# Soft-capped attention over neighbouring token tiles, then top-1 routed expert layer

A Trainium2 kernel in raw Bass, and a series of changes to it. Each change is traced through the code, then its result is given.

The kernel walks 32 token tiles of 128 rows, in pairs, through layer normalisation with modulation, query/key/value projection, soft-capped attention over a tile and the tile before it, an output projection, and routing to one of eight experts. Float32 operands are split into a high part, written by ACT, and a low remainder, mostly written by DVE, so that the PE can rebuild near-float32 products from several float32r passes. The PE takes turns over six PSUM banks through `take`, which waits on the semaphore recorded in `freed` for the bank's last reader. PE, ACT and DVE each run their own software-pipelined loop over `e`, and explicit semaphores counted per tile or per pair order the writers and readers across engines. Before the loops settle, the weights are split piece by piece, with `weights_h` counting high parts and `weights_l` counting low parts.

## The inputs

The reference program's inputs, by name, type and shape:

~~~text
L0_attn_x: float32 [4, 1024, 128]
L0_attn_Wq: float32 [1024, 128]
L0_attn_Wk: float32 [256, 128]
L0_attn_Wv: float32 [256, 128]
L0_attn_Wo: float32 [128, 1024]
L0_ffn_Wg: float32 [128, 8]
L0_ffn_W1: float32 [8, 128, 512]
L0_ffn_b1: float32 [8, 512]
L0_ffn_W2: float32 [8, 512, 128]
L0_ffn_b2: float32 [8, 128]
L0_c: float32 [4, 128]
L0_wmod: float32 [128, 768]
~~~

## The kernel

This version passes the check below. Parts that the changes do not touch are left out, as marked.

~~~python
from contextlib import ExitStack
import numpy as np
import concourse.bass as bass
from concourse import mybir
F32 = mybir.dt.float32
F32R = mybir.dt.float32r
BF16 = mybir.dt.bfloat16
I32 = mybir.dt.int32
U32 = mybir.dt.uint32
ALU = mybir.AluOpType
ACT = mybir.ActivationFunctionType
P = 128
BATCHES = 4
SEQ = 1024
HEADS, KV, D = 16, 4, 64
REP = HEADS // KV
SOFTCAP = 30.0
SCORE_SCALE = 1.0 / (D ** 0.5 * SOFTCAP)
EPS = 1e-5
EXPERTS, FF = 8, 512
FC = FF // P
TOKENS = BATCHES * SEQ
TILES = TOKENS // P
BATCH_TILES = SEQ // P
BLOCKS = TILES // 2
BT = 2 * P
CAP = TOKENS // EXPERTS
ST = CAP // P
HALF = P // 2
HALVES = (slice(0, HALF), slice(HALF, P))
ROW_H, ROW_G, ROW_X, ROW_ID, ROW = 0, P, 2 * P, 3 * P, 400
NO_TOKEN = 1 << 20
K_RING, T_RING, V_RING, VD_RING, P_RING, PM_RING, PAY_RING = 3, 2, 6, 4, 4, 3, 4
LAST = TILES - 1
def is_tile(t):
    return 0 <= t < TILES
def first(t):
    return t % BATCH_TILES == 0
def later_tiles(t):
    return t - (t + BATCH_TILES - 1) // BATCH_TILES
def pairs(t, h, a):
    return 4 * later_tiles(t) + 2 * h + a + 1
def build(nc, x, wq, wk, wv, wo, wg, w1, b1, w2, b2, c, wmod, out):
    sorted_rows = nc.dram_tensor("sorted_rows", [TOKENS, ROW], F32, kind="Internal").ap()
    mod_dram = nc.dram_tensor("mod_dram", [BATCHES, 4 * P], F32, kind="Internal").ap()
    ctx = ExitStack()
    with ctx:
        def sb(name, shape, dt=F32):
            return ctx.enter_context(nc.sbuf_tensor(name, shape, dt))
        def pb(name, shape):
            return ctx.enter_context(nc.psum_tensor(name, shape, F32))
        def sem(name):
            return ctx.enter_context(nc.semaphore(name))
        def sems(*names):
            return [sem(n) for n in names]
        x_sb = sb("x_sb", [P, TILES, P])
        T = sb("T", [P, T_RING, HEADS, BT], F32R)
        KH = sb("KH", [P, K_RING, KV, BT], F32R)
        KL = sb("KL", [P, K_RING, KV, BT], F32R)
        V = sb("V", [P, V_RING, KV * D])
        VD = sb("VD", [P, VD_RING, KV * D])
        PR = sb("PR", [P, P_RING, 2 * REP * P])
        PM = sb("PM", [P, PM_RING, 2 * REP * P])
        OU = sb("OU", [P, 4, REP * P])
        OH = sb("OH", [P, 2, 2, REP * P], F32R)
        OL = sb("OL", [P, 2, 2, REP * P], F32R)
        YT = sb("YT", [P, BT])
        SUMS = sb("SUMS", [P, REP * P])
        RS = sb("RS", [P, HEADS])
        RX = sb("RX", [P, HEADS, D])
        w_stage = sb("w_stage", [P, EXPERTS * FF])
        WqH, WqL = sb("WqH", [P, HEADS * D], F32R), sb("WqL", [P, HEADS * D], F32R)
        WkH, WkL = sb("WkH", [P, KV * D], F32R), sb("WkL", [P, KV * D], F32R)
        WvH, WvL = sb("WvH", [P, KV * D], F32R), sb("WvL", [P, KV * D], F32R)
        WoH, WoL = sb("WoH", [P, 2 * REP, P], F32R), sb("WoL", [P, 2 * REP, P], F32R)
        Wg = sb("Wg", [P, EXPERTS])
# ... lines 77 to 88 left out
        XN = sb("XN", [P, BT])
        XF = sb("XF", [P, BT])
        XH, XL = sb("XH", [P, 2, BT], F32R), sb("XL", [P, 2, BT], F32R)
# ... lines 92 to 95 left out
        PAY = sb("PAY", [P, PAY_RING, ROW])
# ... lines 97 to 117 left out
        for wide in (x_sb[:, :, :].rearrange("p a b -> p (a b)"), T[:, :, :, :].rearrange("p a b c -> p (a b c)").bitcast(F32),
                     KH[:, :, :, :].rearrange("p a b c -> p (a b c)").bitcast(F32)):
            for i in range(wide.shape[1] // (ST * ROW)):
                rows.append(wide[:, i * ST * ROW:(i + 1) * ST * ROW].rearrange("p (s r) -> p s r", r=ROW))
# ... lines 122 to 125 left out
        xTH, xTL = (KL[:, n, :, :].rearrange("p (a b) c -> p a (b c)", a=2) for n in range(2))
        w1H, w1L = (w[:, :].rearrange("p (n f) -> p n f", n=2) for w in (WqH, WqL))
        b2_row = V[:, 0:4, :].rearrange("p a (b n) -> p (a b) n", n=P)
        done_rows = [PM[:, 0, n * ST * P:(n + 1) * ST * P].rearrange("p (s d) -> p s d", s=ST) for n in range(2)]
# ... lines 130 to 140 left out
        consts, c_exped, c_plus, c_inverted, silu_done, columns_done, rows_done, mod_kept, sa_kept, ca_kept = sems(
            "consts", "c_exped", "c_plus", "c_inverted", "silu_done", "columns_done", "rows_done", "mod_kept", "sa_kept", "ca_kept")
        cb_kept, sign_done, size_done, gate_half, gates_kept, weights_h, weights_l = sems(
            "cb_kept", "sign_done", "size_done", "gate_half", "gates_kept", "weights_h", "weights_l")
        stats1_done, mv1_done, var1_done, rstd1_done, normed1, x_turned, xh_done, xf_done, xl_done = sems(
            "stats1_done", "mv1_done", "var1_done", "rstd1_done", "normed1", "x_turned", "xh_done", "xf_done", "xl_done")
# ... lines 147 to 149 left out
        q_low = [sem(f"q_low{g}") for g in range(KV)]
        k_high, k_twice, k_low, k_low_twice = ([sem(f"{n}{m}") for m in range(2)] for n in (
            "k_high", "k_twice", "k_low", "k_low_twice"))
        own_scored, before_scored, merged, tanhed, exped, masked, pv_done, o_kept = sems(
            "own_scored", "before_scored", "merged", "tanhed", "exped", "masked", "pv_done", "o_kept")
        summed, sums_kept, sums_turned, inverted, repeated, rs_turned, scaled, oh_done, ol_done = sems(
            "summed", "sums_kept", "sums_turned", "inverted", "repeated", "rs_turned", "scaled", "oh_done", "ol_done")
        wo_done, yT_kept, y_turned, ga_done, x1_done, stats2_done, mv2_done, var2_done, rstd2_done = sems(
            "wo_done", "yT_kept", "y_turned", "ga_done", "x1_done", "stats2_done", "mv2_done", "var2_done", "rstd2_done")
        n_done, m_done, h2_done, h2_turned, h2_kept, logits_done, l_kept, top_done, at_done, neg_done = sems(
            "n_done", "m_done", "h2_done", "h2_turned", "h2_kept", "logits_done", "l_kept", "top_done", "at_done", "neg_done")
        one_done, seen_done, e_done, gate_done, g_done, placed, loc_done, slot_done, over_done, slot_i_done, id_done = sems(
            "one_done", "seen_done", "e_done", "gate_done", "g_done", "placed", "loc_done", "slot_done", "over_done",
            "slot_i_done", "id_done")
        rows_turned, xTH_kept, xTL_kept, w1H_kept, w1L_kept, up_done, relu_done, down_done, b2_added, g_scaled, x_added = sems(
            "rows_turned", "xTH_kept", "xTL_kept", "w1H_kept", "w1L_kept", "up_done", "relu_done", "down_done", "b2_added",
            "g_scaled", "x_added")
        stage_q = w_stage[:, 0:HEADS * D]
        stage_k = w_stage[:, HEADS * D:(HEADS + KV) * D]
        stage_v = w_stage[:, (HEADS + KV) * D:(HEADS + 2 * KV) * D]
        stage_m = w_stage[:, (HEADS + 2 * KV) * D:(HEADS + 2 * KV) * D + 6 * P]
        stage_o = w_stage[:, EXPERTS * FF - HEADS * D:EXPERTS * FF].rearrange("p (i n) -> p i n", n=P)
        QH = HEADS * D // 2
        split = (
            (WkH[:, :], WkL[:, :], stage_k), (WqH[:, :QH], WqL[:, :QH], stage_q[:, :QH]), (WvH[:, :], WvL[:, :], stage_v),
            (WqH[:, QH:], WqL[:, QH:], stage_q[:, QH:]),
            (WoH[:, REP:, :], WoL[:, REP:, :], stage_o[:, REP:, :]), (WoH[:, :REP, :], WoL[:, :REP, :], stage_o[:, :REP, :]))
        SPLIT_K, SPLIT_Q0, SPLIT_V, SPLIT_Q1, SPLIT_O1, SPLIT_O0 = range(6)
        split_in = (wk_in, wq_in, wv_in, wq_in, wo_in, wo_in)
        CONSTS = 14
        turn_banks = [turns[:, n, :] for n in (0, 1)]
        up_banks = [own[:, 0, :], own[:, 1, :], turns[:, 2, :], turns[:, 3, :]]
        down_banks = [turns[:, n, :] for n in (4, 5)]
        bank = {}
        def program_sp(sp):
            x_v = x.rearrange("(b t p) d -> b p t d", t=BATCH_TILES, p=P)
            sp.dma_start(x_sb[:, 0:BATCH_TILES, :], x_v[0]).then_inc(x_in[0], 16)
            sp.dma_start(cT[:, :], c).then_inc(c_in, 16)
            sp.dma_start(stage_m, wmod).then_inc(wmod_in, 16)
            sp.dma_start(stage_k, wk).then_inc(wk_in, 16)
            sp.dma_start(stage_v, wv).then_inc(wv_in, 16)
            sp.dma_start(stage_q, wq).then_inc(wq_in, 16)
            for b in range(1, BATCHES):
                sp.dma_start(x_sb[:, b * BATCH_TILES:(b + 1) * BATCH_TILES, :], x_v[b]).then_inc(x_in[b], 16)
            wo_v = wo.rearrange("(p h r d) n -> h d p r n", p=2, h=2, r=REP)
            for h in range(2):
                for p in range(2):
                    sp.dma_start(stage_o[h * HALF:(h + 1) * HALF, p * REP:(p + 1) * REP, :], wo_v[h, :, p]).then_inc(wo_in, 16)
            sp.dma_start(Wg[:, :], wg).then_inc(rest_in, 16)
            sp.dma_start(b1_col[:, :, :], b1).then_inc(rest_in, 16)
            sp.wait_ge(consts, CONSTS)
# ... lines 201 to 206 left out
            sp.dma_start(mod[:, :, :, :].rearrange("p b j n -> p (b j n)"),
                         mod_dram.rearrange("b n -> (b n)").unsqueeze(0).to_broadcast([P, BATCHES * 4 * P])).then_inc(mod_in, 16)
            sp.wait_ge(weights_l, len(split))
            sp.wait_ge(columns_done, 1)
            sp.wait_ge(rows_done, 1)
# ... lines 212 to 234 left out
        def program_pe(pe):
            freed = [None] * 6
            place = [0]
            def take(*use):
                n = place[0]
                place[0] = (n + 1) % 6
                if freed[n] is not None:
                    pe.wait_ge(freed[n][0], freed[n][1])
                bank[use] = turns[:, n, :]
                return n, bank[use]
            def three_passes(dst, wh, wl, xh, xl):
                pe.matmul(dst, wh, xh, start=True, stop=False)
                pe.matmul(dst, wh, xl, start=False, stop=False)
                return pe.matmul(dst, wl, xh, start=False, stop=True)
# ... lines 249 to 255 left out
            def project_k(k):
                n, ps = take("k", k)
                pe.wait_ge(xl_done, k + 1)
                for c_ in range(2):
                    w = slice(c_ * P, (c_ + 1) * P)
                    last = three_passes(ps[:, c_ * BT:(c_ + 1) * BT], WkH[:, w], WkL[:, w], XH[:, k % 2, :], XL[:, k % 2, :])
                last.then_inc(k_projected, 1)
                freed[n] = k_low[0], k + 1
            def project_v(k):
                n, ps = take("v", k)
                for j in range(2):
                    tok, dst = slice(j * P, (j + 1) * P), ps[:, j * BT:(j + 1) * BT]
                    pe.matmul(dst, XH[:, k % 2, tok], WvH[:, :], start=True, stop=False)
                    pe.matmul(dst, XL[:, k % 2, tok], WvH[:, :], start=False, stop=False)
                    last = pe.matmul(dst, XH[:, k % 2, tok], WvL[:, :], start=False, stop=True)
                last.then_inc(v_projected, 1)
                freed[n] = v_kept, k + 1
            def project_q(k, g):
                n, ps = take("q", k, g)
                for a in range(2):
                    w = slice((2 * g + a) * P, (2 * g + a + 1) * P)
                    last = three_passes(ps[:, a * BT:(a + 1) * BT], WqH[:, w], WqL[:, w], XH[:, k % 2, :], XL[:, k % 2, :])
                last.then_inc(q_projected[g], 1)
                freed[n] = q_low[g], 2 * k + 2
            def score(dst, t, key_tile, g):
                q = T[:, t // 2 % T_RING, 4 * g:4 * g + 4, (t % 2) * P:(t % 2 + 1) * P]
                at = slice(key_tile % 2 * P, (key_tile % 2 + 1) * P)
                ring = key_tile // 2 % K_RING
                pe.matmul(dst, KH[:, ring, g, at], q, start=True, stop=False)
                return pe.matmul(dst, KL[:, ring, g, at], q, start=False, stop=True)
            def score_own(t, h):
                if t % 2 == 0 and h == 0:
                    for m in range(2):
                        pe.wait_ge(k_low_twice[m], t // 2 + 1)
                if 2 * t + h:
                    pe.wait_ge(tanhed, 2 * t + h)
                for a in range(2):
                    g = 2 * h + a
                    if t % 2 == 0:
                        pe.wait_ge(q_low[g], 2 * (t // 2) + 2)
                    score(own[:, a, :], t, t, g).then_inc(own_scored, 1)
# ... lines 297 to 331 left out
            def turn_sums(t):
                n, ps = take("turned sums", t)
                pe.wait_ge(sums_kept, t + 1)
                for r in range(REP):
                    last = pe.transpose(ps[:, r * P:(r + 1) * P], SUMS[:, r * P:(r + 1) * P], ident[:, :])
                last.then_inc(sums_turned, 1)
                freed[n] = inverted, t + 1
            def turn_rs(t, h):
                n, ps = take("rs", t, h)
                pe.wait_ge(repeated, t + 1)
                for r in range(REP):
                    i = 2 * (h * REP + r)
                    last = pe.transpose(ps[:, r * P:(r + 1) * P], RX[:, i:i + 2, :].rearrange("q a d -> q (a d)"), ident[:, :])
                last.then_inc(rs_turned, 1)
                freed[n] = scaled, 2 * t + h + 1
            def out_project(k):
                n, ps = take("wo", k)
                if k == 0:
                    pe.wait_ge(weights_l, SPLIT_O0 + 1)
                pe.wait_ge(ol_done, 4 * k + 4)
                y = ps[:, 0:BT]
# ... lines 353 to 360 left out
            def turn_y(t):
                n, ps = take("y", t)
                pe.wait_ge(yT_kept, t // 2 + 1)
                pe.transpose(ps[:, 0:P], YT[:, t % 2 * P:(t % 2 + 1) * P], ident[:, :]).then_inc(y_turned, 1)
                freed[n] = ga_done, t + 1
            def turn_h2(t):
                n, ps = take("h2", t)
                pe.wait_ge(h2_done, t + 1)
                pe.transpose(ps[:, 0:P], PAY[:, t % PAY_RING, ROW_H:ROW_H + P], ident[:, :]).then_inc(h2_turned, 1)
                freed[n] = h2_kept, t + 1
            def score_experts(t):
                n, ps = take("logits", t)
                pe.wait_ge(h2_kept, t + 1)
                pe.matmul(ps[:, 0:EXPERTS], h2T[:, :], Wg[:, :], start=True, stop=True).then_inc(logits_done, 1)
                freed[n] = l_kept, t + 1
# ... lines 376 to 386 left out
            for j in range(2):
                last = pe.matmul(ps[:, 4 * j:4 * j + BATCHES], stage_m[:, j * P:(j + 1) * P], siluT[:, :], start=True, stop=True)
            last.then_inc(columns_done, 1)
            freed[n] = ca_kept, 1
            n, ps = take("rows")
            pe.matmul(ps[0:BATCHES, :], siluT[:, :], stage_m[:, 2 * P:6 * P], start=True, stop=True).then_inc(rows_done, 1)
            freed[n] = mod_kept, 1
            pe.wait_ge(consts, CONSTS)
            for e in range(-2, TILES + 6, 2):
                if is_tile(e - 4):
                    out_project((e - 4) // 2)
                if is_tile(e - 2):
                    sums(e - 2)
                if is_tile(e - 1):
                    score_before(e - 1, 0)
                if is_tile(e - 4):
                    turn_y(e - 4)
                if is_tile(e - 5):
                    score_experts(e - 5)
                if is_tile(e - 2):
                    turn_sums(e - 2)
                if is_tile(e):
                    if e == 0:
                        pe.wait_ge(weights_l, SPLIT_Q1 + 1)
                    project_q(e // 2, 0)
                    project_v(e // 2)
                if is_tile(e - 2):
                    attend(e - 2, 1)
                    turn_rs(e - 2, 0)
                if is_tile(e - 1):
                    score_before(e - 1, 1)
                if is_tile(e - 2):
                    turn_rs(e - 2, 1)
                if is_tile(e):
                    project_q(e // 2, 3)
                if is_tile(e - 1):
                    score_own(e - 1, 1)
                if is_tile(e - 5):
                    count(e - 5)
                if is_tile(e):
                    project_q(e // 2, 2)
                if is_tile(e - 1):
                    attend(e - 1, 0)
                if is_tile(e + 2):
                    turn_x(e // 2 + 1)
                if is_tile(e - 4):
                    turn_h2(e - 4)
                if is_tile(e):
                    score_own(e, 0)
                if is_tile(e - 1):
                    sums(e - 1)
                if is_tile(e) and not first(e):
                    score_before(e, 0)
                if is_tile(e - 3):
                    turn_y(e - 3)
                if is_tile(e - 4):
                    score_experts(e - 4)
                if is_tile(e - 1):
                    turn_sums(e - 1)
                    attend(e - 1, 1)
                    turn_rs(e - 1, 0)
                if is_tile(e) and not first(e):
                    score_before(e, 1)
                if is_tile(e - 1):
                    turn_rs(e - 1, 1)
                if is_tile(e + 2):
                    if e == -2:
                        pe.wait_ge(weights_l, SPLIT_Q0 + 1)
                    project_k(e // 2 + 1)
                if is_tile(e):
                    score_own(e, 1)
                if is_tile(e - 4):
                    count(e - 4)
                if is_tile(e + 2):
                    project_q(e // 2 + 1, 1)
                if is_tile(e):
                    attend(e, 0)
                if is_tile(e - 3):
                    turn_h2(e - 3)
                if is_tile(e):
                    score_own(e + 1, 0)
            for n in range(6):
                pe.wait_ge(freed[n][0], freed[n][1])
            pe.wait_ge(tanhed, 2 * TILES)
            def turn_rows(e):
                pe.wait_ge(rows_in[e], 16)
                if e >= 2:
                    pe.wait_ge(xTL_kept, e - 1)
                for s in range(ST):
                    last = pe.transpose(turn_banks[e % 2][:, s * P:(s + 1) * P], rows[e][:, s, ROW_H:ROW_H + P], ident[:, :])
                last.then_inc(rows_turned, 1)
# ... lines 478 to 504 left out
            down(EXPERTS - 2)
            up(EXPERTS - 1)
            down(EXPERTS - 1)
        def program_act(act):
            def split_high(i):
                act.wait_ge(split_in[i], 64 if i in (SPLIT_O0, SPLIT_O1) else 16)
                act.activation(split[i][0], split[i][2], ACT.Copy).then_inc(weights_h, 1)
            def high_x(k):
                b = 2 * k // BATCH_TILES
                act.wait_ge(x_turned, k + 1)
                if k == 0:
                    act.wait_ge(ca_kept, 1)
                if k >= 2:
                    act.wait_ge(v_projected, k - 1)
                    act.wait_ge(k_projected, k - 1)
                    for g in range(KV):
                        act.wait_ge(q_projected[g], k - 1)
                act.activation(XH[:, k % 2, :], bank["x", k][:, 0:BT], ACT.Identity, bias=sa_col[:, b:b + 1],
                               scale=ca_col[:, b:b + 1]).then_inc(xh_done, 1)
            def keep_k(k, m, half, done):
                act.wait_ge(k_projected, k + 1)
                if k >= 3:
                    act.wait_ge(own_scored, 4 * (2 * k - 4) + 4)
                act.activation(KH[half, k % K_RING, m::2, :], bank["k", k][HALVES[m], :].rearrange("p (c n) -> p c n", c=2),
                               ACT.Copy).then_inc(done, 1)
            def keep_v(k):
                act.wait_ge(v_projected, k + 1)
                if k >= 3:
                    act.wait_ge(pv_done, 2 * (2 * k - 4) + 2)
                r = 2 * k % V_RING
                act.activation(V[:, r:r + 2, :], bank["v", k].rearrange("p (t n) -> p t n", t=2), ACT.Copy).then_inc(v_kept, 1)
            def keep_q(k, g, odd):
                act.wait_ge(q_projected[g], k + 1)
                if k >= 2:
                    act.wait_ge(own_scored, 4 * (2 * k - 3) + 4)
                act.activation(T[HALVES[odd], k % T_RING, 4 * g + odd:4 * g + 4:2, :],
                               bank["q", k, g][HALVES[odd], :].rearrange("p (c n) -> p c n", c=2), ACT.Copy).then_inc(q_high[g], 1)
            def weigh(t, h):
                u = 2 * t + h
                if first(t):
                    act.wait_ge(own_scored, 4 * t + 2 * h + 2)
                else:
                    act.wait_ge(merged, pairs(t, h, 1))
                if t >= 2:
                    act.wait_ge(pv_done, u - 3)
                    act.wait_ge(summed, t - 1)
                    act.wait_ge(masked, u - 3)
                pr = PR[:, u % P_RING, :]
                act.activation(pr, own[:, :, :].rearrange("p a n -> p (a n)"), ACT.Tanh, scale=SCORE_SCALE).then_inc(tanhed, 1)
            def expose(t, h):
                u = 2 * t + h
                pr = PR[:, u % P_RING, :]
                act.wait_ge(tanhed, u + 1)
                act.activation(pr, pr, ACT.Exp, scale=SOFTCAP).then_inc(exped, 1)
            def keep_o(t, h):
                u = 2 * t + h
                act.wait_ge(pv_done, u + 1)
                if t >= 2:
                    act.wait_ge(oh_done, u - 3)
                    act.wait_ge(ol_done, u - 3)
                act.activation(OU[:, u % 4, :], bank["pv", t, h], ACT.Copy).then_inc(o_kept, 1)
            def keep_sums(t):
                act.wait_ge(summed, t + 1)
                if t:
                    act.wait_ge(sums_turned, t)
                act.activation(SUMS[:, :], bank["sums", t], ACT.Copy).then_inc(sums_kept, 1)
            def high_o(t, h):
                u = 2 * t + h
                act.wait_ge(scaled, u + 1)
                if t >= 2:
                    act.wait_ge(wo_done, t // 2)
                act.activation(OH[:, t % 2, h, :], OU[:, u % 4, :], ACT.Copy).then_inc(oh_done, 1)
            def keep_y(k):
                act.wait_ge(wo_done, k + 1)
                if k:
                    act.wait_ge(y_turned, 2 * k)
                else:
                    act.wait_ge(consts, CONSTS)
                act.activation(YT[:, :], bank["wo", k][:, 0:BT], ACT.Copy).then_inc(yT_kept, 1)
            def keep_h2(t):
                act.wait_ge(h2_turned, t + 1)
                if t:
                    act.wait_ge(logits_done, t)
                act.activation(h2T[:, :], bank["h2", t][:, 0:P], ACT.Copy).then_inc(h2_kept, 1)
            def exp_gate(t):
                act.wait_ge(neg_done, t + 1)
                if t:
                    act.wait_ge(e_done, t)
                act.activation(e8[:, :], logits[:, t, :], ACT.Exp, bias=neg_top[:, t:t + 1],
                               accum_out=e_sum[:, t:t + 1]).then_inc(e_done, 1)
            act.wait_ge(c_in, 16)
            act.activation(c_e[:, :], cT[:, :], ACT.Exp, scale=-1.0).then_inc(c_exped, 1)
            split_high(SPLIT_K)
            split_high(SPLIT_Q0)
            split_high(SPLIT_V)
            split_high(SPLIT_Q1)
            act.wait_ge(rows_done, 1)
            act.activation(mod4_flat, bank["rows",][0:BATCHES, :], ACT.Copy).then_inc(mod_kept, 1)
            for e in range(-2, TILES + 6, 2):
                k = e // 2
                if is_tile(e):
                    keep_k(k, 1, HALVES[1], k_high[1])
                    keep_k(k, 0, HALVES[0], k_high[0])
                    keep_k(k, 0, HALVES[1], k_twice[0])
                if is_tile(e - 5):
                    keep_h2(e - 5)
                if is_tile(e):
                    keep_q(k, 1, 0)
                    keep_q(k, 1, 1)
                if is_tile(e - 4):
                    keep_y(k - 2)
                if is_tile(e - 2):
                    keep_o(e - 2, 0)
                    keep_sums(e - 2)
                if is_tile(e - 6):
                    exp_gate(e - 6)
                if is_tile(e):
                    keep_q(k, 0, 0)
                    keep_q(k, 0, 1)
# ... lines 624 to 659 left out
                if is_tile(e + 2):
                    keep_k(k + 1, 1, HALVES[0], k_twice[1])
                if is_tile(e - 1):
                    high_o(e - 1, 1)
# ... lines 664 to 666 left out
                if e == 0:
                    split_high(SPLIT_O1)
                    split_high(SPLIT_O0)
            def split_w1(e):
                if e >= 2:
                    act.wait_ge(up_done, FC * (e - 1))
                act.activation(w1H[:, e % 2, :], w1_sb[:, e, :], ACT.Copy).then_inc(w1H_kept, 1)
            def high_rows(e):
                act.wait_ge(rows_turned, e + 1)
                if e >= 2:
                    act.wait_ge(up_done, FC * (e - 1))
                act.activation(xTH[:, e % 2, :], turn_banks[e % 2], ACT.Copy).then_inc(xTH_kept, 1)
# ... lines 679 to 697 left out
        def program_dve(dve):
            def split_low(i):
                dve.wait_ge(weights_h, i + 1)
                dve.tensor_tensor(split[i][1], split[i][2], split[i][0].bitcast(F32), ALU.subtract).then_inc(weights_l, 1)
            def measure1(t):
                dve.wait_ge(x_in[t // BATCH_TILES], 16)
                if t >= 2:
                    dve.wait_ge(mv1_done, t - 1)
                dve.bn_stats(stats1[:, t % 2, :], x_sb[:, t, :]).then_inc(stats1_done, 1)
            def gather1(t):
                dve.wait_ge(stats1_done, t + 1)
                dve.bn_aggr(mv1[:, t, :], stats1[:, t % 2, :]).then_inc(mv1_done, 1)
            def normalise1(t):
                k, j = divmod(t, 2)
                dve.wait_ge(rstd1_done, k + 1)
                if k:
                    dve.wait_ge(x_turned, k)
                dve.tensor_scalar(XN[:, j * P:(j + 1) * P], x_sb[:, t, :], mv1[:, t, 0:1], rstd1[:, t:t + 1],
                                  ALU.subtract, ALU.mult).then_inc(normed1, 1)
            def full_x(k):
                b = 2 * k // BATCH_TILES
                dve.wait_ge(xh_done, k + 1)
                if k:
                    dve.wait_ge(xl_done, k)
                dve.tensor_scalar(XF[:, :], bank["x", k][:, 0:BT], ca_col[:, b:b + 1], sa_col[:, b:b + 1],
                                  ALU.mult, ALU.add).then_inc(xf_done, 1)
            def low_x(k):
                dve.wait_ge(xf_done, k + 1)
                dve.tensor_tensor(XL[:, k % 2, :], XF[:, :], XH[:, k % 2, :].bitcast(F32), ALU.subtract).then_inc(xl_done, 1)
            def low_k(k, m):
                mine = HALVES[m]
                for done in (k_high[m], k_twice[m]):
                    dve.wait_ge(done, k + 1)
                dve.tensor_tensor(KL[mine, k % K_RING, m::2, :], bank["k", k][mine, :].rearrange("p (c n) -> p c n", c=2),
                                  KH[mine, k % K_RING, m::2, :].bitcast(F32), ALU.subtract).then_inc(k_low[m], 1)
            def low_k_twice(k, m):
                dve.wait_ge(k_low[m], k + 1)
                dve.tensor_copy(KL[HALVES[1 - m], k % K_RING, m::2, :],
                                KL[HALVES[m], k % K_RING, m::2, :].bitcast(F32)).then_inc(k_low_twice[m], 1)
            def low_q(k, g, odd):
                mine, other = HALVES[odd], HALVES[1 - odd]
                dve.wait_ge(q_high[g], 2 * k + odd + 1)
                dve.tensor_tensor(T[other, k % T_RING, 4 * g + odd:4 * g + 4:2, :],
                                  bank["q", k, g][mine, :].rearrange("p (c n) -> p c n", c=2),
                                  T[mine, k % T_RING, 4 * g + odd:4 * g + 4:2, :].bitcast(F32), ALU.subtract).then_inc(q_low[g], 1)
            def merge(t, h, a):
                dve.wait_ge(own_scored, 4 * t + 2 * h + a + 1)
                dve.wait_ge(before_scored, pairs(t, h, a))
                dve.copy_predicated(own[:, a, :].rearrange("p (r n) -> p r n", n=P),
                                    before[:, :].bitcast(U32).unsqueeze(1).to_broadcast([P, REP, P]),
                                    bank["before", t, h, a].rearrange("p (r n) -> p r n", n=P)).then_inc(merged, 1)
            def invert(t):
                dve.wait_ge(sums_turned, t + 1)
                if t:
                    dve.wait_ge(repeated, t)
                dve.reciprocal(RS[:, :].rearrange("q (p r h) -> q r p h", p=2, r=REP),
                               bank["turned sums", t][:, 0:REP * P:32].rearrange("q (r p h) -> q r p h", r=REP, p=2)).then_inc(inverted, 1)
            def scale(t, h):
                o = OU[:, (2 * t + h) % 4, :]
                dve.wait_ge(rs_turned, 2 * t + h + 1)
                dve.wait_ge(o_kept, 2 * t + h + 1)
                dve.tensor_tensor(o, bank["rs", t, h], o, ALU.mult).then_inc(scaled, 1)
            def gate_y(t):
                r = t % PAY_RING
# ... lines 762 to 765 left out
                elif t == 0:
                    dve.wait_ge(mod_in, 16)
                    dve.wait_ge(empty_in, 16)
                dve.tensor_tensor(PAY[:, r, ROW_X:ROW_X + P], bank["y", t][:, 0:P], mod[:, t // BATCH_TILES, 0, :],
                                  ALU.mult).then_inc(ga_done, 1)
            def add_x(t):
                xr = PAY[:, t % PAY_RING, ROW_X:ROW_X + P]
                dve.wait_ge(ga_done, t + 1)
                dve.tensor_tensor(xr, xr, x_sb[:, t, :], ALU.add).then_inc(x1_done, 1)
            def measure2(t):
                dve.wait_ge(x1_done, t + 1)
                if t:
                    dve.wait_ge(mv2_done, t)
                dve.bn_stats(stats2[:, :], PAY[:, t % PAY_RING, ROW_X:ROW_X + P]).then_inc(stats2_done, 1)
            def gather2(t):
                dve.wait_ge(stats2_done, t + 1)
                dve.bn_aggr(mv2[:, t, :], stats2[:, :]).then_inc(mv2_done, 1)
            def normalise2(t):
                pay = PAY[:, t % PAY_RING, :]
                dve.wait_ge(rstd2_done, t + 1)
                dve.tensor_scalar(pay[:, ROW_H:ROW_H + P], pay[:, ROW_X:ROW_X + P], mv2[:, t, 0:1], rstd2[:, t:t + 1],
                                  ALU.subtract, ALU.mult).then_inc(n_done, 1)
            def modulate2(t):
                hr = PAY[:, t % PAY_RING, ROW_H:ROW_H + P]
                dve.wait_ge(n_done, t + 1)
                dve.tensor_tensor(hr, hr, mod[:, t // BATCH_TILES, 2, :], ALU.mult).then_inc(m_done, 1)
            def shift2(t):
                hr = PAY[:, t % PAY_RING, ROW_H:ROW_H + P]
                dve.wait_ge(m_done, t + 1)
                dve.tensor_tensor(hr, hr, mod[:, t // BATCH_TILES, 1, :], ALU.add).then_inc(h2_done, 1)
            def keep_logits(t):
                dve.wait_ge(logits_done, t + 1)
                dve.tensor_copy(logits[:, t, :], bank["logits", t][:, 0:EXPERTS]).then_inc(l_kept, 1)
            def top8(t):
                dve.wait_ge(l_kept, t + 1)
                dve.max(top[:, t, :], logits[:, t, :]).then_inc(top_done, 1)
            def which(t):
                dve.wait_ge(top_done, t + 1)
                dve.max_index(top_at[:, t, :], top[:, t, :], logits[:, t, :]).then_inc(at_done, 1)
            def negate(t):
                dve.wait_ge(top_done, t + 1)
                dve.tensor_scalar(neg_top[:, t:t + 1], top[:, t, 0:1], -1.0, None, ALU.mult).then_inc(neg_done, 1)
            def mark(t):
                dve.wait_ge(at_done, t + 1)
                dve.tensor_scalar(onehot[:, t, :], iota8[:, :], top_at[:, t, 0:1], None, ALU.is_equal).then_inc(one_done, 1)
            def add_seen(t):
                dve.wait_ge(one_done, t + 1)
                if t:
                    dve.wait_ge(seen_done, t)
                dve.tensor_tensor(seen[:, t + 1, :], seen[:, t, :], onehot[:, t, :], ALU.add).then_inc(seen_done, 1)
            def invert_gate(t):
                dve.wait_ge(e_done, t + 1)
                dve.reciprocal(gate[:, t:t + 1], e_sum[:, t:t + 1]).then_inc(gate_done, 1)
            def gate_row(t):
                dve.wait_ge(gate_done, t + 1)
                dve.tensor_scalar(PAY[:, t % PAY_RING, ROW_G:ROW_G + P], mod[:, t // BATCH_TILES, 3, :], gate[:, t:t + 1], None,
                                  ALU.mult).then_inc(g_done, 1)
            def locate(t):
                dve.wait_ge(placed, t + 1)
                if t:
                    dve.wait_ge(loc_done, t)
                dve.tensor_tensor_reduce(out=prod8[:, :], in0=bank["count", t][:, 0:EXPERTS], in1=onehot[:, t, :], scale=1.0,
                                         scalar=0.0, op0=ALU.mult, op1=ALU.add, accum_out=loc[:, t:t + 1]).then_inc(loc_done, 1)
            def find_slot(t):
                dve.wait_ge(loc_done, t + 1)
                dve.scalar_tensor_tensor(slot[:, t:t + 1], top_at[:, t, 0:1], float(CAP), loc[:, t:t + 1], ALU.mult,
                                         ALU.add).then_inc(slot_done, 1)
            def find_over(t):
                dve.wait_ge(loc_done, t + 1)
                dve.tensor_scalar(over[:, t:t + 1], loc[:, t:t + 1], float(CAP), float(2 * TOKENS), ALU.is_ge,
                                  ALU.mult).then_inc(over_done, 1)
            def number_slot(t):
                dve.wait_ge(over_done, t + 1)
                dve.wait_ge(slot_done, t + 1)
                dve.tensor_tensor(slot_i[:, t:t + 1], slot[:, t:t + 1], over[:, t:t + 1], ALU.add).then_inc(slot_i_done, 1)
# ... lines 841 to 847 left out
            def keep_columns():
                dve.wait_ge(columns_done, 1)
                dve.tensor_copy(sa_col[:, :], bank["columns",][:, 0:BATCHES]).then_inc(sa_kept, 1)
                dve.tensor_scalar(ca_col[:, :], bank["columns",][:, 4:4 + BATCHES], 1.0, None, ALU.add).then_inc(ca_kept, 1)
            def prepare_mod():
                dve.wait_ge(mod_kept, 1)
                dve.tensor_scalar(mod4[:, 2, :], mod4[:, 2, :], 1.0, None, ALU.add).then_inc(cb_kept, 1)
                dve.tensor_scalar(sign4[:, :, :], gates4, 0.0, 0.5, ALU.is_ge, ALU.subtract).then_inc(sign_done, 1)
                dve.scalar_tensor_tensor(size4[:, :, :], gates4, -1.0, gates4, ALU.mult, ALU.max).then_inc(size_done, 1)
                dve.wait_ge(sign_done, 1)
                dve.wait_ge(size_done, 1)
                dve.scalar_tensor_tensor(size4[:, :, :], size4[:, :, :], 0.25, sign4[:, :, :], ALU.max, ALU.mult).then_inc(gate_half, 1)
                dve.wait_ge(gate_half, 1)
                dve.tensor_scalar(gates4, size4[:, :, :], 2.0, None, ALU.mult).then_inc(gates_kept, 1)
            prepare_silu()
            for e in range(-6, TILES + 8, 2):
# ... lines 864 to 925 left out
                if is_tile(e - 4):
                    shift2(e - 4)
                if is_tile(e - 5):
                    find_slot(e - 5)
                if is_tile(e - 6):
                    number_slot(e - 6)
                if is_tile(e):
                    low_q(k, 3, 1)
                    low_q(k, 2, 0)
                if is_tile(e - 5):
                    find_over(e - 5)
                if is_tile(e):
                    low_q(k, 2, 1)
                if e == -2:
                    keep_columns()
                    split_low(SPLIT_K)
                if is_tile(e + 2):
                    full_x(k + 1)
                if is_tile(e - 5):
                    negate(e - 5)
                if is_tile(e + 2):
                    low_x(k + 1)
                if e == -2:
                    split_low(SPLIT_Q0)
                    split_low(SPLIT_V)
                    split_low(SPLIT_Q1)
                    prepare_mod()
                if is_tile(e) and not first(e):
                    merge(e, 0, 0)
                    merge(e, 0, 1)
                if is_tile(e - 1):
                    invert(e - 1)
                if is_tile(e + 4):
                    normalise1(e + 4)
                if is_tile(e - 5):
                    invert_gate(e - 5)
                if is_tile(e + 6):
                    measure1(e + 6)
                if is_tile(e - 3):
                    gate_y(e - 3)
                if is_tile(e - 4):
                    keep_logits(e - 4)
                if is_tile(e - 3):
                    add_x(e - 3)
                if is_tile(e - 4):
                    top8(e - 4)
                if is_tile(e - 3):
                    measure2(e - 3)
                if is_tile(e - 5):
# ... lines 975 to 1010 left out
                if e == 0:
                    split_low(SPLIT_O1)
                    split_low(SPLIT_O0)
            def low_w1(e):
                dve.wait_ge(w1H_kept, e + 1)
                dve.tensor_tensor(w1L[:, e % 2, :], w1_sb[:, e, :], w1H[:, e % 2, :].bitcast(F32), ALU.subtract).then_inc(w1L_kept, 1)
            def low_rows(e):
                dve.wait_ge(xTH_kept, e + 1)
                dve.tensor_tensor(xTL[:, e % 2, :], turn_banks[e % 2], xTH[:, e % 2, :].bitcast(F32), ALU.subtract).then_inc(xTL_kept, 1)
# ... lines 1020 to 1099 left out
            def low_o(t, h):
                pool.wait_ge(oh_done, 2 * t + h + 1)
                pool.tensor_tensor(OL[:, t % 2, h, :], OU[:, (2 * t + h) % 4, :], OH[:, t % 2, h, :].bitcast(F32),
                                   ALU.subtract).then_inc(ol_done, 1)
            def rstd2_of(t):
                pool.wait_ge(mv2_done, t + 1)
                pool.tensor_scalar(var2[:, t:t + 1], mv2[:, t, 1:2], EPS, 1.0, ALU.add, ALU.mult).then_inc(var2_done, 1)
                pool.wait_ge(var2_done, t + 1)
                pool.tensor_tensor(rstd2[:, t:t + 1], var2[:, t:t + 1], neg_half[:, 0:1], ALU.pow).then_inc(rstd2_done, 1)
# ... lines 1109 to 1175 left out
def kernel(L0_attn_x, L0_attn_Wq, L0_attn_Wk, L0_attn_Wv, L0_attn_Wo, L0_ffn_Wg, L0_ffn_W1, L0_ffn_b1,
# ... lines 1177 to 1195 left out
    args = [nc.dram_tensor(f"{n}_dram", a.shape, F32, kind="ExternalInput").ap() for n, a in arrays.items()]
    out = nc.dram_tensor("out_dram", (TOKENS, P), F32, kind="ExternalOutput").ap()
# ... lines 1198 to 1201 left out
~~~

## The check

Each version is built for the chip and then run in the instruction-level simulator with its race detector on. The run must end, and the outputs must be finite and agree with the reference within bounds. A version can fail by a data race (a PSUM bank conflict among them), a semaphore race, a deadlock, NaN or inf, wrong values, a read of memory that it has not written, or a refusal by the build. The simulator fills memory that was never written with NaN and refuses most reads of bytes that still belong to an earlier tile.

## Change 1, to the kernel above

~~~diff
--- before.py
+++ after.py
@@ -407,7 +407,7 @@
                     turn_sums(e - 2)
                 if is_tile(e):
                     if e == 0:
-                        pe.wait_ge(weights_l, SPLIT_Q1 + 1)
+                        pe.wait_ge(weights_l, SPLIT_Q0 + 1)
                     project_q(e // 2, 0)
                     project_v(e // 2)
                 if is_tile(e - 2):
~~~

At `e == 0` the PE now waits for `weights_l` to reach `SPLIT_Q0 + 1` rather than `SPLIT_Q1 + 1` before `project_q(0, 0)` and `project_v(0)`. Two things are to be checked: whether `project_q(0, 3)` and `project_q(0, 2)` read `WqH[:, QH:]` and `WqL[:, QH:]` only after they are written, and whether `project_v(0)` reads `WvH` and `WvL` only after `split_low(SPLIT_V)`.

`QH` is 512, and `project_q` starts its slices at column `(2 * g + a) * P`: 768:1024 for g = 3 and 512:768 for g = 2. Both lie in `WqL[:, QH:]`, written by `split_low(SPLIT_Q1)`, the fourth call to increment `weights_l`. The new wait asks for `SPLIT_Q0 + 1`, which is 2, and the PE already awaited that count at `e == -2`. It holds nothing back, so it does not put these reads behind their writer.

`WvL` is written by `split_low(SPLIT_V)`, the third increment, which DVE calls after `split_low(SPLIT_Q0)`. The third matmul in `project_v(0)` reads `WvL`. Its `take` is the seventh, after columns, rows, x, k and two q banks, so it reuses the columns bank and waits on `ca_kept`. `keep_columns()` increments that before `split_low(SPLIT_K)` is called.

A count of 2 thus lets the PE read `WvL` while DVE may still be writing it. `project_v(0)` precedes `project_q(0, 3)`, so this race is met before the one on `WqL`.

Verdict: it fails with a data race.

Result: the version failed with a data race.

~~~text
RaceCondition: Single-core race (core 0)
READ(WvL) without proper synchronization with prior op WRITE(WvL) which is DVE instruction #20, but this READ is only synchronized with DVE instructions through #19.
Prior Instruction I-6235 : DVE TensorTensor wait:S[weights_h]>=3 out=[dt.float32r@WvL_set:[[256, 128], [1, 256]]] in=[dt.float32@w_stage_set+1280:[[4096, 128], [1, 256]], dt.float32@WvH_set:[[256, 128], [1, 256]]] op=AluOpType.subtract  update:S[weights_l]++1
Current Instruction I-85 :  PE Matmult out=[dt.float32@turns_set:[[3072, 128], [1, 256]]] in=[dt.float32r@WvL_set:[[256, 128], [1, 256]], dt.float32r@XH_set:[[512, 128], [1, 128]]] start_tensor_calc=False stop_tensor_calc=True tile_size=(128, 128) tile_position=(0, 0) 
~~~

## Change 2, to the kernel above

This one passes the check and is taken as given; a later change starts from it.

~~~diff
--- before.py
+++ after.py
@@ -725,9 +725,9 @@
                 dve.wait_ge(xf_done, k + 1)
                 dve.tensor_tensor(XL[:, k % 2, :], XF[:, :], XH[:, k % 2, :].bitcast(F32), ALU.subtract).then_inc(xl_done, 1)
             def low_k(k, m):
+                dve.wait_ge(k_high[m], k + 1)
+                dve.wait_ge(k_twice[m], k + 1)
                 mine = HALVES[m]
-                for done in (k_high[m], k_twice[m]):
-                    dve.wait_ge(done, k + 1)
                 dve.tensor_tensor(KL[mine, k % K_RING, m::2, :], bank["k", k][mine, :].rearrange("p (c n) -> p c n", c=2),
                                   KH[mine, k % K_RING, m::2, :].bitcast(F32), ALU.subtract).then_inc(k_low[m], 1)
             def low_k_twice(k, m):
~~~

## Change 3, on top of change 2

~~~diff
--- before.py
+++ after.py
@@ -171,10 +171,10 @@
         stage_o = w_stage[:, EXPERTS * FF - HEADS * D:EXPERTS * FF].rearrange("p (i n) -> p i n", n=P)
         QH = HEADS * D // 2
         split = (
-            (WkH[:, :], WkL[:, :], stage_k), (WqH[:, :QH], WqL[:, :QH], stage_q[:, :QH]), (WvH[:, :], WvL[:, :], stage_v),
-            (WqH[:, QH:], WqL[:, QH:], stage_q[:, QH:]),
+            (WkH[:, :], WkL[:, :], stage_k), (WqH[:, QH:], WqL[:, QH:], stage_q[:, QH:]), (WvH[:, :], WvL[:, :], stage_v),
+            (WqH[:, :QH], WqL[:, :QH], stage_q[:, :QH]),
             (WoH[:, REP:, :], WoL[:, REP:, :], stage_o[:, REP:, :]), (WoH[:, :REP, :], WoL[:, :REP, :], stage_o[:, :REP, :]))
-        SPLIT_K, SPLIT_Q0, SPLIT_V, SPLIT_Q1, SPLIT_O1, SPLIT_O0 = range(6)
+        SPLIT_K, SPLIT_Q1, SPLIT_V, SPLIT_Q0, SPLIT_O1, SPLIT_O0 = range(6)
         split_in = (wk_in, wq_in, wv_in, wq_in, wo_in, wo_in)
         CONSTS = 14
         turn_banks = [turns[:, n, :] for n in (0, 1)]
@@ -407,7 +407,7 @@
                     turn_sums(e - 2)
                 if is_tile(e):
                     if e == 0:
-                        pe.wait_ge(weights_l, SPLIT_Q1 + 1)
+                        pe.wait_ge(weights_l, SPLIT_Q0 + 1)
                     project_q(e // 2, 0)
                     project_v(e // 2)
                 if is_tile(e - 2):
@@ -451,7 +451,7 @@
                     turn_rs(e - 1, 1)
                 if is_tile(e + 2):
                     if e == -2:
-                        pe.wait_ge(weights_l, SPLIT_Q0 + 1)
+                        pe.wait_ge(weights_l, SPLIT_Q1 + 1)
                     project_k(e // 2 + 1)
                 if is_tile(e):
                     score_own(e, 1)
@@ -595,9 +595,9 @@
             act.wait_ge(c_in, 16)
             act.activation(c_e[:, :], cT[:, :], ACT.Exp, scale=-1.0).then_inc(c_exped, 1)
             split_high(SPLIT_K)
+            split_high(SPLIT_Q1)
+            split_high(SPLIT_V)
             split_high(SPLIT_Q0)
-            split_high(SPLIT_V)
-            split_high(SPLIT_Q1)
             act.wait_ge(rows_done, 1)
             act.activation(mod4_flat, bank["rows",][0:BATCHES, :], ACT.Copy).then_inc(mod_kept, 1)
             for e in range(-2, TILES + 6, 2):
@@ -946,9 +946,9 @@
                 if is_tile(e + 2):
                     low_x(k + 1)
                 if e == -2:
+                    split_low(SPLIT_Q1)
+                    split_low(SPLIT_V)
                     split_low(SPLIT_Q0)
-                    split_low(SPLIT_V)
-                    split_low(SPLIT_Q1)
                     prepare_mod()
                 if is_tile(e) and not first(e):
                     merge(e, 0, 0)
~~~

The two halves of the query weights trade places in `split`, in the `SPLIT_` numbering, in the `split_high` and `split_low` calls and in both PE waits. Two things are to be checked: whether each `weights_l` count matches the table entries finished by then, and whether the wait at `e == -2` covers the `WqH` and `WqL` columns that `project_q(0, 1)` reads.

The table now runs K, Q1, V, Q0 with indices 0 to 3, and both `split_high` and `split_low` are called in that order. `split_low(i)` waits for `weights_h` at `i + 1`, so the four calls wait for 1, 2, 3 and 4, each covering the high part it subtracts. A `weights_l` count of 2 therefore means K and Q1, and 4 means all of the first four entries. The numbering is consistent with the calls.

At `e == -2` the PE waits for `SPLIT_Q1 + 1`, which is 2. `project_k(0)` needs only entry 0. `project_q(0, 1)` follows in the same trip and reads columns 256:512, below `QH` = 512, so it reads entry 3, `WqL[:, :QH]`.

That entry is the fourth increment. `project_k(0)` also awaits `xl_done`, but `low_x(0)` is called before `split_low(SPLIT_Q1)`. `project_q(0, 1)` takes the fifth of six banks, still unused, so `take` waits for nothing. The wait for 4 stands later, at `e == 0`. The last pass of `three_passes` reads `WqL` unordered against DVE's write.

Verdict: it fails with a data race.

Result: the version failed with a data race.

~~~text
RaceCondition: Single-core race (core 0)
READ(WqL) without proper synchronization with prior op WRITE(WqL) which is DVE instruction #21, but this READ is only synchronized with DVE instructions through #19.
Prior Instruction I-6237 : DVE TensorTensor wait:S[weights_h]>=4 out=[dt.float32r@WqL_set:[[1024, 128], [1, 512]]] in=[dt.float32@w_stage_set:[[4096, 128], [1, 512]], dt.float32@WqH_set:[[1024, 128], [1, 512]]] op=AluOpType.subtract  update:S[weights_l]++1
Current Instruction I-71 :  PE Matmult out=[dt.float32@turns_set+2048:[[3072, 128], [1, 256]]] in=[dt.float32r@XH_set:[[512, 128], [1, 256]], dt.float32r@WqL_set+256:[[1024, 128], [1, 128]]] start_tensor_calc=False stop_tensor_calc=True tile_size=(128, 128) tile_position=(0, 0) 
~~~

## Change 4, to the kernel above

~~~diff
--- before.py
+++ after.py
@@ -171,10 +171,10 @@
         stage_o = w_stage[:, EXPERTS * FF - HEADS * D:EXPERTS * FF].rearrange("p (i n) -> p i n", n=P)
         QH = HEADS * D // 2
         split = (
-            (WkH[:, :], WkL[:, :], stage_k), (WqH[:, :QH], WqL[:, :QH], stage_q[:, :QH]), (WvH[:, :], WvL[:, :], stage_v),
-            (WqH[:, QH:], WqL[:, QH:], stage_q[:, QH:]),
+            (WkH[:, :], WkL[:, :], stage_k), (WqH[:, QH:], WqL[:, QH:], stage_q[:, QH:]), (WvH[:, :], WvL[:, :], stage_v),
+            (WqH[:, :QH], WqL[:, :QH], stage_q[:, :QH]),
             (WoH[:, REP:, :], WoL[:, REP:, :], stage_o[:, REP:, :]), (WoH[:, :REP, :], WoL[:, :REP, :], stage_o[:, :REP, :]))
-        SPLIT_K, SPLIT_Q0, SPLIT_V, SPLIT_Q1, SPLIT_O1, SPLIT_O0 = range(6)
+        SPLIT_K, SPLIT_Q1, SPLIT_V, SPLIT_Q0, SPLIT_O1, SPLIT_O0 = range(6)
         split_in = (wk_in, wq_in, wv_in, wq_in, wo_in, wo_in)
         CONSTS = 14
         turn_banks = [turns[:, n, :] for n in (0, 1)]
~~~

The two query halves trade places in `split` and in the `SPLIT_` numbering, while the order of calls and waits by name stays as printed. Two things are to be checked: whether each `split_low` wait on `weights_h` can be met and covers the high part it reads, and whether the PE's `weights_l` waits cover every weight column read after them.

By name, ACT still calls `split_high` for K, Q0, V, Q1, and each name still selects the same weight columns. These four calls wait only for `wk_in`, `wq_in` or `wv_in`, and all stand before `act.wait_ge(rows_done, 1)`, so `weights_h` reaches 4 on loads alone. DVE's calls now carry indices 0, 3, 2, 1 and wait for 1, 4, 3 and 2. The wait for 4 in `split_low(SPLIT_Q0)` comes before the V and Q1 subtractions on the same engine. It covers the high parts of all three, although Q1's own wait is only 2.

On the PE, `SPLIT_Q0 + 1` is now 4 and `SPLIT_Q1 + 1` is 2. The 4 is awaited at `e == -2`, ahead of `project_k(0)`, `project_q(0, 1)`, `project_v(0)` and every other query projection, so all four low parts exist before any is read. The later wait for 2 is already met.

The count of 4 can be reached: after `split_low(SPLIT_Q0)`, already awaited here by the kernel above, DVE calls V and Q1 with waits on `weights_h` only. `SPLIT_O1` and `SPLIT_O0` keep 4 and 5.

Verdict: it passes the check.

Result: the version passed the check.

## Change 5, to the kernel above

~~~diff
--- before.py
+++ after.py
@@ -451,7 +451,7 @@
                     turn_rs(e - 1, 1)
                 if is_tile(e + 2):
                     if e == -2:
-                        pe.wait_ge(weights_l, SPLIT_Q0 + 1)
+                        pe.wait_ge(weights_l, SPLIT_Q1 + 1)
                     project_k(e // 2 + 1)
                 if is_tile(e):
                     score_own(e, 1)
~~~

At `e == -2` the PE now waits for `weights_l` to reach `SPLIT_Q1 + 1` instead of `SPLIT_Q0 + 1` before `project_k(0)`. Two things are to be checked: whether DVE reaches `split_low(SPLIT_Q1)` without needing any PE work that follows this wait, and whether ACT reaches `split_high(SPLIT_Q1)` without needing such work either.

The earlier wait, `SPLIT_Q0 + 1`, was 2 and needed `split_low(SPLIT_K)` and `split_low(SPLIT_Q0)`. DVE calls `full_x(0)` and `low_x(0)` between those two, so the PE's wait already depended on them, and the `turn_x(0)` that feeds them stands ahead of it. The new count is 4. The added calls are `split_low(SPLIT_V)` and `split_low(SPLIT_Q1)`, which follow `split_low(SPLIT_Q0)` directly. Each has one wait, on `weights_h` at 3 and at 4, so DVE reaches the fourth increment without any PE work from behind the wait.

On ACT, `split_high` for K, Q0, V and Q1 are four consecutive calls before `act.wait_ge(rows_done, 1)`. Each waits for 16 on a load semaphore. SP starts the loads of `wk`, `wv` and `wq` before its `sp.wait_ge(consts, CONSTS)`. `weights_h` therefore reaches 4 without the PE's projections, and no circle closes.

The data stay ordered too. A count of 4 includes the K part read by `project_k(0)` and columns 256:512 read by `project_q(0, 1)`. The identical wait at `e == 0` is then already met.

Verdict: it passes the check.

Result: the version passed the check.
